# A change to a kernel

A Trainium2 kernel in raw Bass. Each change is traced through the code before it is run; then its result is given, and at the end why.

## The inputs

The reference program's inputs, by name, type and shape:

~~~text
L0_attn_x: float32 [4, 512, 128]
L0_attn_w_kv_down: float32 [128, 128]
L0_attn_w_kv_up: float32 [128, 2048]
L0_attn_w_q: float32 [128, 1024]
L0_attn_w_out: float32 [1024, 128]
L0_ffn_ln1_g: float32 [128]
L0_ffn_ln1_b: float32 [128]
L0_ffn_Wqkv: float32 [128, 384]
L0_ffn_Wproj: float32 [128, 128]
L0_ffn_ln2_g: float32 [128]
L0_ffn_ln2_b: float32 [128]
L0_ffn_Wgate: float32 [128, 8]
L0_ffn_W1: float32 [8, 128, 512]
L0_ffn_b1: float32 [8, 512]
L0_ffn_W2: float32 [8, 512, 128]
L0_ffn_b2: float32 [8, 128]
L1_attn_Wq: float32 [128, 128]
L1_attn_Wk: float32 [128, 128]
L1_attn_Wv: float32 [128, 128]
L1_attn_Wo: float32 [128, 128]
L1_attn_bo: float32 [128]
L1_ffn_w_gate: int32 [384, 128]
L1_ffn_w_up: int32 [384, 128]
L1_ffn_w_down: int32 [128, 384]
~~~

## The kernel

This version passes the check below. Parts that the changes do not touch are left out, as marked.

~~~python
from contextlib import ExitStack
import numpy as np
import concourse.bass as bass
from concourse import mybir
F32 = mybir.dt.float32
F32R = mybir.dt.float32r
BF16 = mybir.dt.bfloat16
I32 = mybir.dt.int32
ALU = mybir.AluOpType
ACT = mybir.ActivationFunctionType
AX_X = mybir.AxisListType.X
P = 128
B, T, C = 4, 512, 128
TILES = T // P
HEADS = 16
HD_A = 64
# ... lines 17 to 22 stand in the diff
HT = HID // P
EPS = 1e-5
GROUP = 4
GROUPS = HEADS // GROUP
# ... lines 27 to 33 stand in the diff
STEPS = ST_TILES + LAG
P_RING = 4
FULL_RING = 4
ST_BANKS = 3
PV_BANKS = 2
# ... lines 39 to 42 left out
STACK_READS = 2 * PIECES
# ... lines 44 to 67 left out
class Tally:
    def __init__(self, sem, per, start=0):
        self.sem, self.per, self.start = sem, per, start
    def at(self, b, k):
        return b * self.per + (self.start + k)
    def after(self, batches, per):
        return Tally(self.sem, per, self.start + batches * self.per)
class Work:
# ... lines 76 to 80 left out
    def first(cls, names, ready, free):
# ... lines 82 to 94 left out
    def wait_copied(self, eng, b, name):
        n = self.index[name]
        t = self.free[n % WORK_BANKS]
        eng.wait_ge(t.sem, t.at(b, n // WORK_BANKS + 1))
    def wait_ready(self, eng, b, name):
        eng.wait_ge(self.ready.sem, self.ready.at(b, self.index[name] + 1))
def first_operands():
    return ["hT", "lat"] + [f"q{h}" for h in range(HEADS)] + [f"v{k}" for k in EARLY_VALUES]
def max_of(n):
    m = n + AHEAD
    return m % ST_TILES, m >= ST_TILES
def attention_names(own, following, tail=()):
    names = []
    for n in range(STEPS):
        m, is_next = max_of(n)
        if n < ST_TILES and not is_next:
            names.append(f"max{m}")
# ... lines 112 to 118 stand in the diff
                names.append("next_turn")
        names += own(n)
        if following is not None:
            names += following(n)
    return names + list(tail) + ["out"]
FIRST_MAXIMA = [f"max{m}" for m in range(AHEAD)] + ["turn0"]
ROTATED = ["q", "qr", "k", "kr"]
# ... lines 126 to 131 left out
def first_following(n):
    names = ["hT"] * (n == TURN_STEP) + ["lat"] * (n == LATENT_STEP)
    names += [f"q{h}" for h in range(HEADS) if query_step(h) == n]
# ... lines 135 to 154 left out
    def at(n):
        names = ["hT"] * (n == TURN_STEP)
        return names + [x for k, x in enumerate(products) if n == OPERAND_STEP + 2 * k]
    return at
def finished(n, per_bank):
# ... lines 160 to 163 left out
    return h // per_bank if h % per_bank == per_bank - 1 else None
def last_tile(use, per_bank):
    h = use * per_bank + per_bank - 1
    return PAIR_TILES * (h // 2) + PAIR_TILES - 2 + h % 2
def division_steps(per_bank):
    at = {}
    for p in range(HEADS // per_bank // 2):
        for k in range(TILES + 1):
            at.setdefault(min(last_tile(2 * p + 1, per_bank) + LAG + 2 + k, STEPS), []).append((p, k))
    return at
def program(nc, x, w_down, w_upv, w_qT, w_kT, w_out, ln1g, ln1b, w_small,
            ln2g, ln2b, w_gate, w1, b1, w2, b2, c_bo, f_gate, f_up, f_down,
            ident_d, mask_d, maskT_d, cos_d, sin_d, sel_d, tri_d, order_d, out):
    with ExitStack() as ctx:
        def sb(name, shape, dt=F32):
            return ctx.enter_context(nc.sbuf_tensor(name, shape, dt))
        def sem(name):
            return ctx.enter_context(nc.semaphore(name))
        work = [ctx.enter_context(nc.psum_tensor(f"work{k}", [P, 512], F32)) for k in range(WORK_BANKS)]
        st = [ctx.enter_context(nc.psum_tensor(f"scores{k}", [P, 512], F32)) for k in range(ST_BANKS)]
# ... lines 184 to 194 left out
        hT = sb("hT", [P, T])
        latent = sb("latent", [P, T])
        yT = sb("yT", [P, HEADS // 2, T])
# ... lines 198 to 200 left out
        sums = sb("sums", [P, 2, T])
        full = sb("full", [P, FULL_RING, 512])
        PH = sb("PH", [P, P_RING, 512], F32R)
        PL = sb("PL", [P, P_RING, 512], F32R)
        MX = sb("MX", [P, 2, TILES, GROUP])
        MR = sb("MR", [P, TILES, GROUP])
        MS = sb("MS", [P, TILES, P], BF16)
        MT = sb("MT", [P, 2, T], BF16)
# ... lines 209 to 219 left out
        QH, QL, QS, KS, W1, W2 = shared(
            [("QH", [P, HEADS, T], F32R), ("QL", [P, HEADS, T], F32R)],
            [("QS", [P, HEADS, T], BF16), ("KS", [P, HEADS, T], BF16),
             ("W1", [P, EXPERTS, FFN], F32), ("W2", [P, EXPERTS * FT, C], F32)])
        VH, VL, VS = shared(
            [("VH", [P, TILES, HEADS, P], F32R), ("VL", [P, TILES, HEADS, HD_A], F32R)],
            [("VS", [P, TILES * GROUPS, BLOCKS], F32R)])
        M, Wv, latN, Wo, latH, latL, piece, cos, rot, sin, WfI, Wf = shared(
            [("M", [P, HEADS, P], F32), ("Wv", [P, HEADS * HD_A], F32), ("latN", [P, T], F32R),
             ("Wo", [P, HEADS // 2, C], F32), ("latH", [P, T], F32R), ("latL", [P, T], F32R)],
            [("piece", [P, 2, PIECES, T], BF16), ("cos", [P, T], F32), ("rot", [P, 2, T], F32), ("sin", [P, T], F32)],
            [("WfI", [P, 3 * HID], I32), ("Wf", [P, 3 * HID], F32)])
        identf = sb("identf", [P, P])
        identb = sb("identb", [P, P], BF16)
        maskb = sb("maskb", [P, P], BF16)
        maskTb = sb("maskTb", [P, P], BF16)
        selb = sb("selb", [P, GROUP, P], BF16)
        trib = sb("trib", [P, P], BF16)
        onesb = sb("onesb", [P, P], BF16)
# ... lines 239 to 244 left out
        bos = bo[:, :].rearrange("p (o c) -> p o c", o=1).to_broadcast([P, TILES, C])
# ... lines 246 to 261 left out
        before = sb("before", [P, TILES + 1, EXPERTS])
        maskb16 = sb("maskb16", [P, TILES, EXPERTS], BF16)
        before16 = sb("before16", [P, TILES, EXPERTS], BF16)
        keep = sb("keep", [P, TILES, EXPERTS])
        ge = sb("ge", [P, TILES, EXPERTS])
# ... lines 267 to 272 stand in the diff
        loaded_b, loaded_moe, loaded_f = sem("loaded_b"), sem("loaded_moe"), sem("loaded_f")
# ... lines 274 to 279 stand in the diff
            def __init__(self, work, **tallies):
                self.work, self.tallies = work, tallies
                self.var, self.rstd, self.normed, self.step = [tallies.get(k) for k in (
                    "var", "rstd", "normed", "step")]
                self.scores, self.probs, self.low, self.pv = [tallies.get(k) for k in (
                    "scores", "probs", "low", "pv")]
                self.y, self.pieces, self.high, self.latents = [tallies.get(k) for k in (
                    "y", "pieces", "high", "latents")]
                self.split, self.spilt, self.stripes, self.done = [tallies.get(k) for k in (
                    "split", "spilt", "stripes", "done")]
                self.inverse, self.rows = [tallies.get(k) for k in ("inverse", "rows")]
# ... lines 291 to 296 stand in the diff
                return cls(work, **{k: Tally(sem(f"{tag}_{k}"), per, start) for k, (per, start) in tallies.items()})
            def then(self, batches, work, **per):
                return Stage(work,
                             **{k: t.after(batches, per.get(k, t.per)) for k, t in self.tallies.items()})
        def attention_phases(tag, work, own, following, last_own, tail, uses, steps, norms=1, last_steps=0, **others):
            first = Stage.first(tag, work, norms=norms, step=(steps + 3, 0), scores=(0, 0),
                                probs=(0, ST_BANKS), low=(0, FULL_RING), pv=(0, P_RING), y=(0, PV_BANKS),
                                inverse=(0, 0), rows=(0, 2 * TILES), pieces=(1, 0),
                                **{k: (per[0], 0) for k, per in others.items()})
            core = dict(scores=ST_TILES, probs=ST_TILES, low=ST_TILES, pv=ST_TILES, y=uses,
                        inverse=uses // 2 * TILES, rows=uses // 2 * TILES)
            loop = first.then(1, work.then(1, attention_names(own, following)), step=steps + 3 * GROUPS + last_steps,
                              pieces=GROUPS, **core, **{k: per[1] for k, per in others.items()})
            last = loop.then(B - 1, loop.work.then(B - 1, attention_names(last_own, None, tail)), step=3 * (GROUPS - 1) + last_steps,
                             pieces=GROUPS - 1, var=0, rstd=0, normed=0, **core,
                             **{k: per[2] for k, per in others.items()})
            return first, loop, last
# ... lines 314 to 322 stand in the diff
                                      first_own, first_following, before_second, FIRST_MAXIMA, HEADS, 3,
                                      high=(HEADS + early + 1, HEADS + early + late + 1, late), latents=(1, 1, 0))
        B0, B1, B2 = small_phases("b", A2.work, ROTATED, before_experts, 2, 15)
        M0 = Stage.first("m", B2.work, step=(M_STEPS, 0), exp=(1, 0), masks=(1, 0), gate=(1, 0), taken=(1, 0),
                         expert=(0, 0), added=(0, PV_BANKS), done=(0, 0))
        M1 = M0.then(1, B2.work.then(1, expert_names(next_routing)), expert=EXPERTS, added=EXPERTS, done=1)
        M2 = M1.then(B - 1, M1.work.then(B - 1, expert_names(third_attention) + FIRST_MAXIMA),
                     step=0, exp=0, masks=0, gate=0, taken=0, var=0, rstd=0, normed=0)
        C0, C1, C2 = small_phases("c", M2.work, ["q", "k"], before_ffn, 1, 9, 1)
        F0 = Stage.first("f", C2.work, step=(3, 0))
        F1 = F0.then(1, C2.work.then(1, FFN_NAMES + ["hT", "out"]))
# ... lines 334 to 339 left out
        def stripes(place):
            at = VS[:, :, 4 * HD_S * place:4 * HD_S * place + GROUP * STRIPE]
# ... lines 342 to 344 left out
        def _(sp):
            for t in A0.work.free:
                sp.sem_inc(t.sem, t.start)
            for s in (A0, B0, C0):
                for t in (s.probs, s.low, s.pv, s.y, s.rows):
                    sp.sem_inc(t.sem, t.start)
            sp.sem_inc(M0.added.sem, M0.added.start)
            sp.sem_inc(fold_free, WORK_BANKS)
            tokens_in = x.rearrange("(t p) c -> p t c", p=P)
            sp.dma_start(X[:, 0:TILES, :], tokens_in[:, 0:TILES, :]).then_inc(loaded_x, 16)
            for dst, src in ((WqT, w_qT.rearrange("(a p) c -> p a c", p=P)),
                             (WkT, w_kT.rearrange("(a p) c -> p a c", p=P))):
                sp.dma_start(dst, src).then_inc(loaded_fold, 16)
            for dst, src in ((identf[:, :], ident_d), (order[:, :, :], order_d)):
                sp.dma_start(dst, src).then_inc(loaded_const, 16)
            sp.dma_start(X[:, TILES:, :], tokens_in[:, TILES:, :]).then_inc(loaded_rest, 16)
            for dst, src in ((Wd[:, :], w_down), (Wv[:, :], w_upv),
                             (Wo[:, :, :], w_out.rearrange("(a p) c -> p a c", p=P))):
                sp.dma_start(dst, src).then_inc(loaded_a, 16)
            for dst, src in ((bo[:, :], c_bo.to_broadcast([P, C])),
                             (ln[:, 0:1], ln1g), (ln[:, 1:2], ln1b), (ln[:, 2:3], ln2g), (ln[:, 3:4], ln2b)):
                sp.dma_start(dst, src).then_inc(loaded_b, 16)
            sp.dma_start(small[:, :, :], w_small.rearrange("(a p) c -> p a c", p=P)).then_inc(loaded_b, 16)
            def spill(s, b):
                for w, home in enumerate((q_pieces, k_pieces)):
# ... lines 370 to 375 stand in the diff
                for r in range(PIECES):
                    rows = slice(r * PIECES * HD_S, (r + 1) * PIECES * HD_S)
                    sp.dma_start(QS[rows, heads, :], q_pieces[heads].rearrange("h g d t -> (g d) h t")
                                 ).then_inc(s.stack[g].sem, 16)
            def stack_keys(s, g):
                heads = slice(GROUP * g, GROUP * g + GROUP)
                for r in range(PIECES):
# ... lines 383 to 422 stand in the diff
                sp.dma_start(out.rearrange("(t p) c -> p t c", p=P)[:, rows, :], X[:, rows, :]).then_inc(stored, 16)
            with sp.Fori(0, B - 1) as b:
                store(F1, b, b)
            store(F2, 0, B - 1)
            sp.wait_ge(stored, 16 * B)
        @block.gpsimd
        def _(pool):
            nc.gpsimd.memset(neghalf[:, :], -0.5).then_inc(setup, 1)
            nc.gpsimd.memset(MS[:, :, :], 0.0).then_inc(setup, 1)
            nc.gpsimd.memset(onesb[:, :], 1.0).then_inc(setup, 1)
            nc.gpsimd.memset(before[:, 0, :], 0.0).then_inc(setup, 1)
            pool.wait_ge(setup, 4)
            for dst, src in ((identb[:, :], ident_d), (maskb[:, :], mask_d), (maskTb[:, :], maskT_d),
                             (selb[:, :, :], sel_d), (trib[:, :], tri_d)):
# ... lines 437 to 440 left out
            def low_part(s, b, n):
                pool.wait_ge(s.probs.sem, s.probs.at(b, n + 1))
                nc.gpsimd.tensor_tensor(PL[:, n % P_RING, :], full[:, n % FULL_RING, :],
                                        PH[:, n % P_RING, :].bitcast(F32), ALU.subtract).then_inc(s.low.sem, 1)
            def attention(s, b, following, norms, norm_step):
                for n in range(ST_TILES):
                    if n == norm_step:
                        for k in range(norms):
                            inverse_root(following, b, k)
                    low_part(s, b, n)
            def stage(phases, norms, following, last_norms, last_norm_step):
                _, loop, last = phases
                with pool.Fori(0, B - 1) as b:
                    attention(loop, b, loop, norms, NORM_STEP)
                attention(last, 0, following, last_norms, last_norm_step)
            inverse_root(A0, 0, 0)
            nc.gpsimd.memset(VH[:, :, :, HD_A:2 * HD_A].bitcast(F32), 1.0).then_inc(ones_filled, 1)
            stage((A0, A1, A2), 1, B0, 2, SECOND_NORM_STEP)
            pool.wait_ge(A2.pv.sem, A2.pv.at(0, ST_TILES))
            nc.gpsimd.memset(VS[:, :, :].bitcast(F32), 0.0).then_inc(zeroed, 1)
            pool.wait_ge(zeroed, 1)
            for place in (2, 3):
                for i in range(TILES):
                    nc.gpsimd.memset(stripes(place)[:, GROUPS * i:GROUPS * (i + 1)].bitcast(F32), 1.0
                                     ).then_inc(zeroed, 1)
            stage((B0, B1, B2), 2, M0, 1, NORM_STEP)
            with pool.Fori(0, B - 1) as b:
                inverse_root(M1, b, 0)
            inverse_root(C0, 0, 0)
            stage((C0, C1, C2), 1, F0, 1, NORM_STEP)
# ... lines 471 to 473 left out
        def _(pe):
# ... lines 475 to 484 left out
            def max_scores(s, b, name, m, passes):
                s.work.wait_free(pe, b, name)
                bank = work[s.work.bank(name)]
                for h, i, c, w in max_tile(m):
                    q, k = passes[0]
                    pe.matmul(bank[:, c:c + w], q(h, i * P, (i + 1) * P), k(h, 0, w), start=True, stop=False)
                    last = pe.matmul(bank[:, c + w - P:c + w], identb[:, :], maskb[:, :], start=False, stop=True)
                last.then_inc(s.work.ready.sem, 1)
            def turn_max(s, b, name, k):
                pe.wait_ge(s.pieces.sem, s.pieces.at(b, k))
                s.work.wait_free(pe, b, name)
                bank = work[s.work.bank(name)][:, :].bitcast(BF16)
                for i in range(TILES):
                    last = pe.transpose(bank[:, i * P:(i + 1) * P], MS[:, i, :], identb[:, :])
                last.then_inc(s.work.ready.sem, 1)
# ... lines 500 to 515 stand in the diff
                for part, of in ((PH, high), (PH, low), (PL, high)):
                    if of is None:
                        continue
                    if part is PL:
                        pe.wait_ge(s.low.sem, s.low.at(b, n + 1))
                    for h, j, c, w in pair_tile(n):
                        use = h // per_bank
                        first = part is PH and of is high and j == 0 and h % per_bank == 0
                        if first:
                            pe.wait_ge(s.y.sem, s.y.at(b, use - PV_BANKS + 1))
                        final = part is PL and h % per_bank == per_bank - 1 and (j == 2 if h % 2 == 0 else j == 3)
                        block = of(h, j)
                        last = pe.matmul(pv[use % PV_BANKS][0:block.shape[1], T - w:T], block,
                                         part[:, n % P_RING, c:c + w], start=first, stop=final,
                                         skip_group_check=True)
                last.then_inc(s.pv.sem, 1)
            def copied(s, b, names):
                for k in range(WORK_BANKS):
# ... lines 534 to 555 stand in the diff
                                turn_max(s, b, "next_turn", GROUPS)
                    own(n)
                    if following is not None:
                        following(n)
# ... lines 560 to 566 stand in the diff
                for i in range(TILES):
                    pe.wait_ge(s.rows.sem, s.rows.at(b, s.rows.per - TILES + i + 1))
                    for k, (y, w) in enumerate(rows):
                        last = pe.matmul(bank[:, i * C:(i + 1) * C], y[:, i * P:(i + 1) * P], w,
                                         start=k == 0, stop=k == len(rows) - 1)
                last.then_inc(s.work.ready.sem, 1)
            pe.wait_ge(loaded_fold, 16 * 2)
            for h in range(HEADS):
# ... lines 575 to 579 left out
            pe.wait_ge(fold_free, HEADS + WORK_BANKS)
# ... lines 581 to 589 left out
            def operands_ready(s, b):
                copied(s, b, [f"q{h}" for h in range(HEADS)] + [f"v{k}" for k in EARLY_VALUES])
                pe.wait_ge(s.latents.sem, s.latents.at(b, 1))
            queries_h, queries_l = lambda h, c0, c1: QH[:, h, c0:c1], lambda h, c0, c1: QL[:, h, c0:c1]
            latents_h, latents_l = lambda h, c0, c1: latH[:, c0:c1], lambda h, c0, c1: latL[:, c0:c1]
            passes = [(queries_h, latents_h), (queries_l, latents_h), (queries_h, latents_l)]
            next_passes = [(queries_h, lambda h, c0, c1: latN[:, c0:c1])]
            rows = [(yT[:, k, :], Wo[:, k, :]) for k in range(HEADS // 2)]
            high, low = lambda h, j: VH[:, j, h, :], lambda h, j: VL[:, j, h, :]
            def first_attention(s, b, following, beside, tail):
                def own(n):
                    for k in LATE_VALUES:
                        if value_step(k) == n:
                            value(s, b, k)
                    beside(n)
                    if n == LAG + ST_TILES // 2:
                        copied(s, b, [f"v{k}" for k in LATE_VALUES])
                def next_maxima(n):
# ... lines 608 to 614 stand in the diff
            latents(A0, 0)
            for name in first_operands()[2:]:
                if name == "v0":
                    A0.work.wait_copied(pe, 0, "lat")
                (query if name[0] == "q" else value)(A0, 0, int(name[1:]))
# ... lines 620 to 622 left out
            first_maxima(A0, passes)
            pe.wait_ge(ones_filled, 1)
            with pe.Fori(0, B - 1) as b:
                def following(n):
# ... lines 627 to 630 left out
                    for h in range(HEADS):
# ... lines 632 to 643 left out
                    last = pe.matmul(work[s.work.bank("v")][:, i * C:(i + 1) * C], hT[:, i * P:(i + 1) * P], wv,
                                     start=True, stop=True)
                last.then_inc(s.work.ready.sem, 1)
            def stacked(s, b, groups):
                for g in groups:
# ... lines 649 to 655 stand in the diff
                    def own(n):
                        if n == 0:
                            small_values(s, b, wv)
                        beside(n)
                        if n == LAG:
                            s.work.wait_copied(pe, b, "v")
# ... lines 662 to 671 stand in the diff
                            turn_h(loop, b)
                        for k, (name, w) in enumerate(products):
                            if n == OPERAND_STEP + 2 * k:
                                if k == 0:
                                    loop.work.wait_copied(pe, b, "hT")
# ... lines 677 to 682 stand in the diff
                s.work.wait_free(pe, b, "logits")
                for i in range(TILES):
                    last = pe.matmul(work[s.work.bank("logits")][:, i * EXPERTS:(i + 1) * EXPERTS],
                                     hT[:, i * P:(i + 1) * P], Wg[:, :], start=True, stop=True)
                last.then_inc(s.work.ready.sem, 1)
            def count(s, b):
# ... lines 689 to 692 left out
                pe.matmul(bank, onesb[:, :], before16[:, :, :].rearrange("p i e -> p (i e)"), start=False, stop=True
# ... lines 694 to 707 left out
            def experts(s, b, following):
# ... lines 709 to 723 left out
                        last.then_inc(s.work.ready.sem, 1)
                    following(e)
                    if e >= 1:
                        expert_out(s, b, e - 1)
# ... lines 728 to 733 stand in the diff
                for k, (name, w) in enumerate(second_products):
                    if n == SECOND_OPERAND_STEP + 2 * k:
                        if k == 0:
                            B0.work.wait_copied(pe, 0, "hT")
                        product(B0, 0, name, w, hT[:, :])
            def second_maxima():
                stacked(B0, 0, range(GROUPS))
                first_maxima(B0, stacks)
            pe.wait_ge(loaded_b, 16 * 6)
            first_attention(A2, 0, None, second_operands, second_maxima)
            def first_routing(n):
                if n == TURN_STEP:
                    turn_h(M0, 0)
                if n == LOGITS_STEP:
# ... lines 748 to 753 stand in the diff
            with pe.Fori(0, B - 1) as b:
                def routing(e):
                    if e == 1:
                        turn_h(M1, b)
# ... lines 758 to 764 left out
            def before_third():
                def following(e):
                    if e == 1:
                        turn_h(C0, 0)
                    if e == 2:
                        C0.work.wait_copied(pe, 0, "hT")
                    for k, (name, w) in enumerate(third_products):
                        if e == 2 + k:
                            product(C0, 0, name, w, hT[:, :])
                experts(M2, 0, following)
                stacked(C0, 0, range(GROUPS))
                first_maxima(C0, stacks)
# ... lines 777 to 779 left out
            small_attention((C0, C1, C2), third_products, CWv, CWo, before_third, first_ffn)
            C2.work.wait_copied(pe, 0, "hT")
# ... lines 782 to 803 left out
        def _(act):
# ... lines 805 to 808 left out
            def exponential(s, b, n, scale):
                act.wait_ge(s.scores.sem, s.scores.at(b, n + 1))
                act.wait_ge(s.low.sem, s.low.at(b, n - FULL_RING + 1))
# ... lines 812 to 815 left out
            def copy(s, b, name, dst, src=None):
                s.work.wait_ready(act, b, name)
                nc.scalar.activation(dst, bank(s, name)[:, :] if src is None else src, ACT.Copy
                                     ).then_inc(free(s, name), 1)
            def take_out(s, b, use, per_bank):
                half = slice(HD_A * (use % 2), HD_A * (use % 2 + 1))
                act.wait_ge(s.pv.sem, s.pv.at(b, last_tile(use, per_bank) + 1))
# ... lines 823 to 826 left out
            def attention(s, b, scale, per_bank, more):
                for n in range(STEPS + 1):
                    if n < ST_TILES:
                        exponential(s, b, n, scale)
                    use = finished(n - LAG - 1, per_bank)
                    if use is not None:
                        take_out(s, b, use, per_bank)
                    more(n)
            for h in range(HEADS):
                act.wait_ge(folded, h + 1)
                nc.scalar.activation(M[:, h, :], work[h % WORK_BANKS][:, 0:P], ACT.Copy).then_inc(fold_free, 1)
            def high_part(s, b, name, dst, src):
                s.work.wait_ready(act, b, name)
                nc.scalar.activation(dst, src, ACT.Copy).then_inc(s.high.sem, 1)
# ... lines 841 to 845 left out
            def latent_high(s, b):
                s.work.wait_copied(act, b, "lat")
                nc.scalar.activation(latH[:, :], latent[:, :], ACT.Copy).then_inc(s.high.sem, 1)
# ... lines 849 to 856 left out
            with act.Fori(0, B - 1) as b:
                def more(n):
# ... lines 859 to 861 left out
                    for h in range(HEADS):
# ... lines 863 to 869 left out
                attention(A1, b, HD_A ** -0.5, 1, more)
            def small_values(s, b):
                s.work.wait_ready(act, b, "v")
                src = bank(s, "v")[:, :].rearrange("p (g h d) -> p g h d", h=GROUP, d=HD_S)
                nc.scalar.activation(stripes(0), src, ACT.Copy).then_inc(s.stripes.sem, 1)
# ... lines 875 to 881 left out
            def small(phases, rope, beside):
                _, loop, last = phases
                with act.Fori(0, B - 1) as b:
                    def more(n):
                        if n == 0:
                            small_values(loop, b)
                        if n == TURN_STEP:
                            small_hT(loop, b, rope)
                    attention(loop, b, HD_S ** -0.5, GROUP, more)
                def own(n):
# ... lines 892 to 894 left out
                attention(last, 0, HD_S ** -0.5, GROUP, own)
# ... lines 896 to 919 left out
            def before_second(n):
                late_value(A2, 0, n)
                if n == SECOND_TURN_STEP:
                    small_hT(B0, 0, True)
            act.wait_ge(loaded_b, 16 * 6)
            attention(A2, 0, HD_A ** -0.5, 1, before_second)
            act.wait_ge(loaded_moe, 16 * 5)
            act.wait_ge(zeroed, 1 + 2 * TILES)
            small((B0, B1, B2), True, first_routing)
# ... lines 929 to 936 left out
            def before_third(e):
                if e == 1:
                    small_hT(C0, 0, False)
# ... lines 940 to 943 left out
            small((C0, C1, C2), False, first_ffn)
# ... lines 945 to 955 left out
        def _(dve):
            v = nc.vector
            class Steps:
# ... lines 959 to 964 left out
                def end(self):
                    assert self.n == self.s.step.per, (self.s.step.sem, self.n)
# ... lines 967 to 987 left out
            def row_maxima(s, b, name, m):
                s.work.wait_ready(dve, b, name)
                src, g = bank(s, name), m // GROUP_TILES
                blocks = max_tile(m)
                if len(blocks) == 2 and blocks[0][3] == blocks[1][3]:
                    h, i, _, w = blocks[0]
                    last = v.tensor_reduce(MX[:, g % 2, i, h % GROUP:h % GROUP + 2],
                                           src[:, :].rearrange("p (h k) -> p h k", h=2), AX_X, ALU.max, negate=True)
                else:
                    for h, i, c, w in blocks:
                        last = v.tensor_reduce(MX[:, g % 2, i, h % GROUP:h % GROUP + 1], src[:, c:c + w], AX_X,
                                               ALU.max, negate=True)
                last.then_inc(free(s, name), 1)
            def split_maxima(s, b, step, g, prefix):
                for m in range(GROUP_TILES * (g + 1) - 3, GROUP_TILES * (g + 1)):
                    s.work.wait_copied(dve, b, f"{prefix}{m}")
                mx = MX[:, g % 2]
                p1, p2, p3 = [MS[:, :, 32 * k:32 * k + GROUP] for k in range(PIECES)]
# ... lines 1006 to 1009 left out
            def turned(s, b, name, g):
                s.work.wait_ready(dve, b, name)
                v.tensor_copy(MT[:, g % 2, :], bank(s, name)[:, :].bitcast(BF16)[:, 0:T]).then_inc(free(s, name), 1)
# ... lines 1013 to 1023 left out
            def first_maxima(s, step):
                for m in range(AHEAD):
                    row_maxima(s, 0, f"max{m}", m)
                split_maxima(s, 0, step, 0, "max")
                turned(s, 0, "turn0", 0)
            def attention(s, b, step, per_bank, own, following):
                divisions = division_steps(per_bank)
                for n in range(STEPS + 1):
                    if n < ST_TILES:
                        m, is_next = max_of(n)
                        if not is_next:
                            row_maxima(s, b, f"max{m}", m)
# ... lines 1036 to 1048 stand in the diff
                        following(n)
                    for p, k in divisions.get(n, []):
                        divide(s, b, p, k)
            def batch(a, b):
# ... lines 1053 to 1057 left out
            class Lows:
                def __init__(self, s, b):
                    self.s, self.b, self.n = s, b, 0
                def wait(self):
                    self.n += 1
                    dve.wait_ge(self.s.high.sem, self.s.high.at(self.b, self.n))
# ... lines 1064 to 1071 left out
            def value_low(s, b, lows, k):
                high, low = first_values(k)
                lows.wait()
                v.tensor_tensor(low, bank(s, f"v{k}")[:, :].rearrange("p (h c) -> p h c", c=HD_A),
                                high.bitcast(F32), ALU.subtract).then_inc(free(s, f"v{k}"), 1)
# ... lines 1077 to 1093 left out
            with dve.Fori(0, B - 1) as b:
                s, step, lows = A1, Steps(A1, b), Lows(A1, b)
                def following(n):
# ... lines 1097 to 1100 left out
                    for h in range(HEADS):
# ... lines 1102 to 1106 left out
                attention(s, b, step, 1, lambda n: late_value(s, b, lows, n), following)
# ... lines 1108 to 1121 left out
            def stripes_low(s, b):
                dve.wait_ge(s.stripes.sem, s.stripes.at(b, 1))
                src = bank(s, "v")[:, :].rearrange("p (g h d) -> p g h d", h=GROUP, d=HD_S)
                v.tensor_tensor(stripes(1), src, stripes(0).bitcast(F32), ALU.subtract).then_inc(free(s, "v"), 1)
# ... lines 1126 to 1131 left out
            def rotated(s, b, step, w):
                name, turn = (("q", "qr"), ("k", "kr"))[w]
# ... lines 1134 to 1136 left out
                s.work.wait_ready(dve, b, turn)
                v.tensor_tensor(rot[:, 1, :], bank(s, turn)[:, :], sin[:, :], ALU.mult).then_inc(free(s, turn), 1)
                s.work.wait_copied(dve, b, name)
                s.work.wait_copied(dve, b, turn)
                step(v.tensor_tensor(qk, rot[:, 0, :], rot[:, 1, :], ALU.add))
                split_operand(s, b, step, w)
            step, lows, b_step = Steps(A2, 0), Lows(A2, 0), Steps(B0, 0)
            def before_second(n):
                late_value(A2, 0, lows, n)
                if n == SECOND_NORM_STEP:
                    second_norms(B0, 0, b_step, X[:, 0:TILES, :])
                if n == SECOND_OPERAND_STEP:
                    dve.wait_ge(loaded_rot, 32)
                for w in range(2):
                    if n == SECOND_OPERAND_STEP + 4 * w + 2:
                        rotated(B0, 0, b_step, w)
            attention(A2, 0, step, 1, before_second, None)
            first_maxima(B0, b_step)
# ... lines 1155 to 1162 left out
            with dve.Fori(0, B - 1) as b:
                s, step = B1, Steps(B1, b)
# ... lines 1165 to 1171 left out
                attention(s, b, step, GROUP, lambda n: own_stripes(s, b, n), following)
# ... lines 1173 to 1175 left out
            def spread(row):
                return row.rearrange("p (i o) -> p i o", o=1).to_broadcast([P, TILES, EXPERTS])
# ... lines 1178 to 1214 left out
            def add_expert(s, b, e):
                dve.wait_ge(s.expert.sem, s.expert.at(b, e + 1))
                for i in range(TILES):
                    last = v.scalar_tensor_tensor(acc[:, i, :], pv[e % PV_BANKS][:, i * C:(i + 1) * C],
# ... lines 1219 to 1237 left out
            step, m_step = Steps(B2, 0), Steps(M0, 0)
            def first_routing(n):
                own_stripes(B2, 0, n)
# ... lines 1241 to 1250 left out
            attention(B2, 0, step, GROUP, first_routing, None)
            B2.work.wait_ready(dve, 0, "out")
            v.tensor_tensor(batch(U, B - 1), batch(U, B - 1), tokens(B2, "out"), ALU.add
                            ).then_inc(free(B2, "out"), 1)
            B2.work.wait_copied(dve, 0, "out")
# ... lines 1256 to 1281 left out
            step = Steps(C0, 0)
            def before_third(e):
                if e == 0:
                    layernorm(C0, 0, step, 0, X[:, 0:TILES, :], H).then_inc(C0.normed.sem, 1)
                for w in range(2):
                    if e == 3 + w:
                        plain(C0, 0, step, w)
            experts(M2, 0, lambda a: batch(a, B - 1), before_third)
            dve.wait_ge(M2.done.sem, M2.done.at(0, 1))
            first_maxima(C0, step)
            step.end()
            with dve.Fori(0, B - 1) as b:
                s, step = C1, Steps(C1, b)
# ... lines 1295 to 1300 left out
                attention(s, b, step, GROUP, lambda n: own_stripes(s, b, n), following)
# ... lines 1302 to 1305 left out
            step, f_step = Steps(C2, 0), Steps(F0, 0)
            def first_ffn(n):
                own_stripes(C2, 0, n)
# ... lines 1309 to 1314 left out
            attention(C2, 0, step, GROUP, first_ffn, None)
            C2.work.wait_ready(dve, 0, "out")
            step(v.tensor_tensor(batch(X, B - 1), batch(X, B - 1), bos, ALU.add))
            v.tensor_tensor(batch(X, B - 1), batch(X, B - 1), tokens(C2, "out"), ALU.add
                            ).then_inc(free(C2, "out"), 1)
            C2.work.wait_copied(dve, 0, "out")
# ... lines 1321 to 1336 left out
def constants():
# ... lines 1338 to 1340 left out
    sel = np.zeros((P, GROUP, P), np.float32)
    for k in range(PIECES):
        for j in range(GROUP):
            sel[32 * k + j, j, :] = 1
    inv_freq = np.float32(1.0) / np.float32(10000.0) ** (np.arange(0, HD_S, 2, dtype=np.float32) / np.float32(HD_S))
    ang = np.arange(T, dtype=np.float32)[None, :] * inv_freq.astype(np.float32)[:, None]
# ... lines 1347 to 1350 left out
    return dict(ident=ident, mask=mask, maskT=mask.T, cos=cos, sin=sin, sel=sel, tri=tri, order=order.astype(np.float32))
def kernel(**inputs):
# ... lines 1353 to 1357 left out
    hd = HEADS * HD_A
    qkv = a["L0_ffn_Wqkv"].reshape(C, HEADS, 3 * HD_S)
# ... lines 1360 to 1362 left out
    def twice(w):
        w = w.reshape(GROUPS, 1, C // GROUPS, C)
        return np.concatenate([w, w], axis=1).reshape(2 * C, C)
    data = {
        "x": a["L0_attn_x"].reshape(B * T, C),
        "w_down": a["L0_attn_w_kv_down"], "w_upv": up[:, hd:],
        "w_qT": a["L0_attn_w_q"].T, "w_kT": up[:, :hd].T, "w_out": a["L0_attn_w_out"],
# ... lines 1370 to 1376 left out
        "b1": a["L0_ffn_b1"].reshape(EXPERTS * FT, P).T,
        "w2": a["L0_ffn_W2"].reshape(EXPERTS * FFN, C), "b2": a["L0_ffn_b2"],
        "c_bo": a["L1_attn_bo"].reshape(1, C),
        "f_gate": a["L1_ffn_w_gate"].T, "f_up": a["L1_ffn_w_up"].T, "f_down": a["L1_ffn_w_down"].T,
# ... lines 1381 to 1387 left out
    for name, value in data.items():
        value = np.ascontiguousarray(value)
        arrays[f"in_{name}"] = value
        args.append(nc.dram_tensor(f"in_{name}", value.shape, _mybir.dt.from_np(value.dtype),
                                   kind="ExternalInput").ap())
    args.append(nc.dram_tensor("out_0", (B * T, C), F32, kind="ExternalOutput").ap())
    program(nc, *args)
    r = _run(nc, [arrays], core_ids=[0])
    return r.results[0]["out_0"].reshape(B, T, C)
~~~

## The check

Each version is built for the chip and then run in the instruction-level simulator with its race detector on. The run must end, and the outputs must be finite and agree with the reference within bounds. A version can fail by a data race, a semaphore race, a deadlock, NaN or inf, wrong values, a read of memory that it has not written, or a refusal by the build. The simulator fills memory that was never written with NaN and refuses most reads of bytes that still belong to an earlier tile.

## Change 1, to the kernel above

~~~diff
--- before.py
+++ after.py
@@ -17,6 +17,7 @@
 HD_S = C // HEADS
 PIECES = 3
 STACK = PIECES * PIECES * HD_S
+SHIFTED = STACK + PIECES
 EXPERTS, FFN, CAP = 8, 512, 512
 FT = FFN // P
 HID = 384
@@ -27,7 +28,9 @@
 PAIR_TILES = 5
 ST_TILES = HEADS // 2 * PAIR_TILES
 GROUP_TILES = GROUP // 2 * PAIR_TILES
-AHEAD = 13
+AHEAD = 16
+SPLIT_STEP = 2 * GROUP_TILES - AHEAD
+TURN_MAX_STEP = SPLIT_STEP + 1
 CONSTS, TABLES = 2, 5
 M_STEPS = 26
 LAG = 3
@@ -112,7 +115,7 @@
         if n < ST_TILES and is_next and following is not None:
             names.append(f"next_max{m}")
         g = n // GROUP_TILES + 1
-        if n < ST_TILES and n % GROUP_TILES == GROUP_TILES - 2:
+        if n < ST_TILES and n % GROUP_TILES == TURN_MAX_STEP:
             if g < GROUPS:
                 names.append(f"turn{g}")
             elif following is not None:
@@ -267,6 +270,7 @@
         geT = sums[0:EXPERTS, 0, :].rearrange("e (i c) -> e i c", c=P)
         q_pieces = nc.dram_tensor("q_pieces", [HEADS, PIECES, HD_S, T], BF16).ap()
         k_pieces = nc.dram_tensor("k_pieces", [HEADS, 2 * PIECES - 1, HD_S, T], BF16).ap()
+        max_pieces = nc.dram_tensor("max_pieces", [GROUPS, PIECES, GROUP, T], BF16).ap()
         loaded_x, loaded_rest, loaded_fold = sem("loaded_x"), sem("loaded_rest"), sem("loaded_fold")
         loaded_a, loaded_const = sem("loaded_a"), sem("loaded_const")
         loaded_tables, loaded_rot = sem("loaded_tables"), sem("loaded_rot")
@@ -274,6 +278,7 @@
         setup, ones_filled = sem("setup"), sem("ones_filled")
         folded, fold_free = sem("folded"), sem("fold_free")
         zeroed = sem("zeroed")
+        key_ones = sem("key_ones")
         stored = sem("stored")
         ffn_weights = sem("ffn_weights")
         class Stage:
@@ -291,6 +296,8 @@
                 self.exp, self.masks, self.gate, self.taken, self.expert, self.added = [tallies.get(k) for k in (
                     "exp", "masks", "gate", "taken", "expert", "added")]
                 self.stack = [tallies.get(f"stack{g}") for g in range(GROUPS)]
+                self.maxima_out = tallies.get("maxima_out")
+                self.peaks = [tallies.get(f"peaks{g}") for g in range(GROUPS)]
             @classmethod
             def first(cls, tag, work, norms=1, **others):
                 tallies = {"var": (norms, 0), "rstd": (norms, 0), "normed": (1, 0), **others}
@@ -314,9 +321,12 @@
         def small_phases(tag, work, products, last_own, norms, steps, last_steps=0):
             spills = 16 * (3 * PIECES - 1)
             stacks = {f"stack{g}": (16 * STACK_READS, 16 * STACK_READS, 0) for g in range(GROUPS)}
+            peaks = {f"peaks{g}": (16 * (g == 0), 16, 16 * (g > 0)) for g in range(GROUPS)}
+            sent = 16 * PIECES
             return attention_phases(tag, work, small_own, small_following(products), last_own, (), GROUPS, steps,
                                     norms, last_steps, split=(2, 2, 0), spilt=(spills, spills, 0),
-                                    stripes=(0, 1, 1), **stacks)
+                                    stripes=(0, 1, 1), maxima_out=(sent, GROUPS * sent, (GROUPS - 1) * sent),
+                                    **stacks, **peaks)
         early, late = len(EARLY_VALUES), len(LATE_VALUES)
         A0, A1, A2 = attention_phases("a", Work.first(first_operands() + FIRST_MAXIMA, sem("product_ready"),
                                                       [sem(f"bank{k}_free") for k in range(WORK_BANKS)]),
@@ -370,6 +380,7 @@
                     sp.wait_ge(s.split.sem, s.split.at(b, w + 1))
                     for place in range(home.shape[1]):
                         sp.dma_start(home[:, place], piece[:, w, place % PIECES, :]).then_inc(s.spilt.sem, 16)
+            def landed(s, b):
                 sp.wait_ge(s.spilt.sem, s.spilt.at(b, s.spilt.per))
             def stack_queries(s, g):
                 heads = slice(GROUP * g, GROUP * g + GROUP)
@@ -383,40 +394,66 @@
                     rows = slice(r * PIECES * HD_S, (r + 1) * PIECES * HD_S)
                     sp.dma_start(KS[rows, heads, :], k_pieces[heads, r:r + PIECES].rearrange("h g d t -> (g d) h t")
                                  ).then_inc(s.stack[g].sem, 16)
-            def spill_and_stack(s, b):
+            def shift(s, b, name, g, k):
+                s.work.wait_copied(sp, b, name)
+                for r in range(PIECES):
+                    sp.dma_start(max_pieces[g, r], MT[32 * r:32 * r + GROUP, g % 2, :]).then_inc(s.maxima_out.sem, 16)
+                sp.wait_ge(s.maxima_out.sem, s.maxima_out.at(b, 16 * PIECES * k))
+                sp.dma_start(QS[STACK:SHIFTED, GROUP * g:GROUP * g + GROUP, :], max_pieces[g]
+                             ).then_inc(s.peaks[g].sem, 16)
+            def restack(s, b, g):
+                sp.wait_ge(s.scores.sem, s.scores.at(b, GROUP_TILES * (g + 1)))
+                stack_queries(s, g)
+                stack_keys(s, g)
+            def following_stacks(s, b):
+                shift(s, b, "turn1", 1, 1)
                 spill(s, b)
-                for g in range(GROUPS):
-                    sp.wait_ge(s.scores.sem, s.scores.at(b, GROUP_TILES * (g + 1)))
-                    stack_queries(s, g)
-                    stack_keys(s, g)
+                shift(s, b, "turn2", 2, 2)
+                landed(s, b)
+                restack(s, b, 0)
+                restack(s, b, 1)
+                shift(s, b, "turn3", 3, 3)
+                restack(s, b, 2)
+                shift(s, b, "next_turn", 0, GROUPS)
+                restack(s, b, 3)
             sp.wait_ge(A2.scores.sem, A2.scores.at(0, 1))
             for dst, src in ((cos[:, :], cos_d), (sin[:, :], sin_d)):
                 sp.dma_start(dst, src).then_inc(loaded_rot, 16)
             spill(B0, 0)
+            landed(B0, 0)
             for g in range(GROUPS):
                 sp.wait_ge(A2.scores.sem, A2.scores.at(0, PAIR_TILES * (g + 1)))
                 stack_queries(B0, g)
             for g in range(GROUPS):
                 sp.wait_ge(A2.scores.sem, A2.scores.at(0, PAIR_TILES * (GROUPS + g + 1)))
                 stack_keys(B0, g)
+            ones = onesb[0:PIECES, :].rearrange("p (o c) -> p o c", o=1).to_broadcast([PIECES, HEADS * TILES, P])
+            sp.dma_start(KS[STACK:SHIFTED, :, :].rearrange("p h (i c) -> p (h i) c", c=P), ones).then_inc(key_ones, 16)
+            shift(B0, 0, "turn0", 0, 1)
             for dst, src in ((Wg[:, :], w_gate), (W1[:, :, :], w1.rearrange("e d f -> d e f")),
                              (b1s[:, :, :], b1.rearrange("p (e f) -> p e f", e=EXPERTS)),
                              (W2[:, :, :], w2.rearrange("(a p) c -> p a c", p=P)), (b2s[:, :], b2)):
                 sp.dma_start(dst, src).then_inc(loaded_moe, 16)
             with sp.Fori(0, B - 1) as b:
-                spill_and_stack(B1, b)
+                following_stacks(B1, b)
+            for g in range(1, GROUPS):
+                shift(B2, 0, f"turn{g}", g, g)
             sp.wait_ge(B2.scores.sem, B2.scores.at(0, ST_TILES))
             spill(C0, 0)
+            landed(C0, 0)
             for g in range(GROUPS):
                 stack_queries(C0, g)
                 stack_keys(C0, g)
+            shift(C0, 0, "turn0", 0, 1)
             with sp.Fori(0, B - 1) as b:
-                spill_and_stack(C1, b)
+                following_stacks(C1, b)
             sp.wait_ge(C2.spilt.sem, C2.spilt.at(0, 0))
             for dst, src in ((WfI[:, 0:HID], f_gate), (WfI[:, HID:2 * HID], f_up),
                              (WfI[:, 2 * HID:3 * HID].rearrange("p (a c) -> p a c", c=C),
                               f_down.rearrange("(a p) c -> p a c", p=P))):
                 sp.dma_start(dst, src).then_inc(loaded_f, 16)
+            for g in range(1, GROUPS):
+                shift(C2, 0, f"turn{g}", g, g)
             def store(s, b, to):
                 s.work.wait_copied(sp, b, "out")
                 rows = bass.ds(to * TILES, TILES)
@@ -500,16 +537,20 @@
             def scores(s, b, n, passes):
                 g = n // GROUP_TILES
                 if g > 0 and n % GROUP_TILES == 0:
-                    s.work.wait_copied(pe, b, f"turn{g}")
+                    if s.high is None:
+                        pe.wait_ge(s.peaks[g].sem, s.peaks[g].at(b, s.peaks[g].per))
+                    else:
+                        s.work.wait_copied(pe, b, f"turn{g}")
                 pe.wait_ge(s.probs.sem, s.probs.at(b, max(n - ST_BANKS + 1, 0)))
                 bank = st[n % ST_BANKS]
                 for h, j, c, w in pair_tile(n):
                     q0 = j * P
                     for k, (q, key) in enumerate(passes):
                         pe.matmul(bank[:, c:c + w], key(h, q0, q0 + P), q(h, q0, q0 + w), start=k == 0, stop=False)
-                    pe.matmul(bank[:, c:c + P], identb[:, :], maskTb[:, :], start=False, stop=False)
-                    last = pe.matmul(bank[:, c:c + w], selb[:, h % GROUP, :], MT[:, g % 2, q0:q0 + w],
-                                     start=False, stop=True)
+                    last = pe.matmul(bank[:, c:c + P], identb[:, :], maskTb[:, :], start=False, stop=s.high is None)
+                    if s.high is not None:
+                        last = pe.matmul(bank[:, c:c + w], selb[:, h % GROUP, :], MT[:, g % 2, q0:q0 + w],
+                                         start=False, stop=True)
                 last.then_inc(s.scores.sem, 1)
             def values(s, b, n, high, low, per_bank):
                 pe.wait_ge(s.probs.sem, s.probs.at(b, n + 1))
@@ -534,22 +575,27 @@
                     there = [name for name in names if s.work.bank(name) == k]
                     if there:
                         s.work.wait_copied(pe, b, there[-1])
+            def maxima_in_place(s, b, name):
+                if s.high is not None:
+                    s.work.wait_copied(pe, b, name)
+            def peaks_in_place(s, b):
+                pe.wait_ge(s.peaks[0].sem, s.peaks[0].at(b, s.peaks[0].per))
             def first_maxima(s, passes):
                 for m in range(AHEAD):
                     max_scores(s, 0, f"max{m}", m, passes)
                 turn_max(s, 0, "turn0", 1)
-                s.work.wait_copied(pe, 0, "turn0")
-            def attention(s, b, passes, high, low, per_bank, own, following, next_maxima):
+                maxima_in_place(s, 0, "turn0")
+            def attention(s, b, passes, of_maxima, high, low, per_bank, own, following, next_maxima):
                 for n in range(STEPS):
                     if n < ST_TILES:
                         scores(s, b, n, passes)
                         m, is_next = max_of(n)
                         if not is_next:
-                            max_scores(s, b, f"max{m}", m, passes)
+                            max_scores(s, b, f"max{m}", m, of_maxima)
                         elif following is not None:
                             max_scores(s, b, f"next_max{m}", m, next_maxima(n))
                         g = n // GROUP_TILES + 1
-                        if n % GROUP_TILES == GROUP_TILES - 2:
+                        if n % GROUP_TILES == TURN_MAX_STEP:
                             if g < GROUPS:
                                 turn_max(s, b, f"turn{g}", g)
                             elif following is not None:
@@ -560,7 +606,7 @@
                     if n >= LAG:
                         values(s, b, n - LAG, high, low, per_bank)
                 if following is not None:
-                    s.work.wait_copied(pe, b, "next_turn")
+                    maxima_in_place(s, b, "next_turn")
             def output(s, b, rows):
                 s.work.wait_free(pe, b, "out")
                 bank = work[s.work.bank("out")]
@@ -608,7 +654,7 @@
                     if n + AHEAD == ST_TILES:
                         copied(s, b, [f"q{h}" for h in range(HEADS) if query_step(h) < n])
                     return next_passes
-                attention(s, b, passes, high, low, 1, own, following, next_maxima)
+                attention(s, b, passes, passes, high, low, 1, own, following, next_maxima)
                 tail()
                 output(s, b, rows)
             turn_h(A0, 0)
@@ -649,7 +695,6 @@
                     pe.wait_ge(s.stack[g].sem, s.stack[g].at(b, s.stack[g].per))
             def small_attention(phases, products, wv, wo, before, beside_last):
                 first, loop, last = phases
-                passes = stacks
                 rows = [(yT[:, k, :], wo[:, k, :]) for k in range(2)]
                 high = lambda h, j: VS[:, j * GROUPS + h // GROUP, h % GROUP * P:(h % GROUP + 1) * P]
                 def small(s, b, following, beside):
@@ -662,10 +707,11 @@
                     def next_maxima(n):
                         if (n + AHEAD) % GROUP_TILES == 0:
                             stacked(s, b, [(n + AHEAD - ST_TILES) // GROUP_TILES])
-                        return passes
-                    attention(s, b, passes, high, None, GROUP, own, following, next_maxima)
+                        return stacks
+                    attention(s, b, shifted, stacks, high, None, GROUP, own, following, next_maxima)
                     output(s, b, rows)
                 before()
+                peaks_in_place(first, 0)
                 with pe.Fori(0, B - 1) as b:
                     def following(n):
                         if n == TURN_STEP:
@@ -677,6 +723,7 @@
                                 product(loop, b, name, w, hT[:, :])
                     small(loop, b, following, lambda n: None)
                     stacked(loop, b, range(GROUPS))
+                    peaks_in_place(loop, b)
                 small(last, 0, None, beside_last)
             def logits(s, b):
                 s.work.wait_copied(pe, b, "hT")
@@ -728,6 +775,7 @@
                 expert_out(s, b, EXPERTS - 1)
             second_products = tuple(zip(ROTATED, (BWq, BWqr, BWk, BWkr)))
             stacks = [(lambda h, c0, c1: QS[0:STACK, h, c0:c1], lambda h, c0, c1: KS[0:STACK, h, c0:c1])]
+            shifted = [(lambda h, c0, c1: QS[0:SHIFTED, h, c0:c1], lambda h, c0, c1: KS[0:SHIFTED, h, c0:c1])]
             def second_operands(n):
                 if n == SECOND_TURN_STEP:
                     turn_h(B0, 0)
@@ -748,6 +796,7 @@
                     logits(M0, 0)
                 if n == COUNT_STEP:
                     count(M0, 0)
+            pe.wait_ge(key_ones, 16)
             pe.wait_ge(loaded_moe, 16 * 5)
             small_attention((B0, B1, B2), second_products, BWv, BWo, lambda: None, first_routing)
             routed(M0, 0)
@@ -1036,13 +1085,13 @@
                         elif following is not None:
                             row_maxima(s, b, f"next_max{m}", m)
                         g = n // GROUP_TILES + 1
-                        if g < GROUPS and n % GROUP_TILES == GROUP_TILES - 3:
+                        if g < GROUPS and n % GROUP_TILES == SPLIT_STEP:
                             split_maxima(s, b, step, g, "max")
-                        if g < GROUPS and n % GROUP_TILES == GROUP_TILES - 2:
+                        if g < GROUPS and n % GROUP_TILES == TURN_MAX_STEP:
                             turned(s, b, f"turn{g}", g)
-                        if following is not None and n == ST_TILES - 3:
+                        if following is not None and g == GROUPS and n % GROUP_TILES == SPLIT_STEP:
                             split_maxima(s, b, step, 0, "next_max")
-                        if following is not None and n == ST_TILES - 2:
+                        if following is not None and g == GROUPS and n % GROUP_TILES == TURN_MAX_STEP:
                             turned(s, b, "next_turn", 0)
                     own(n)
                     if following is not None:
~~~

### Trace

1. Hunks in order.
- Constants: `SHIFTED` = 72+3 = 75. `AHEAD` 13→16, `SPLIT_STEP` = 20-16 = 4, `TURN_MAX_STEP` = 5.
- `attention_names`: turn names move from step residue 8 to 5.
- DRAM `max_pieces` [4,3,4,512] BF16, semaphore `key_ones`, tallies `maxima_out` and `peaks0..3`.
- SP: `spill` split from `landed`; `shift`, `restack`, `following_stacks`; a ones DMA into `KS[72:75]`; shifts for B0, B2, C0, C2.
- PE `scores`: small stages wait for `peaks`, drop the `selb` matmul and contract 75 rows; maxima keep 72 rows.
- PE `first_maxima` and `attention`: `maxima_in_place`, `peaks_in_place`, the argument `of_maxima`, the wait on `key_ones`.
- DVE: split at residue 4, turn at residue 5.

2. Ring MX, two slots. `max_of(n)` gives m=n+16. First maxima cover m=0..15: group 0 in slot 0, m=10..15 in slot 1. At n=3, m=19 completes group 1; at n=4, m=20 starts group 2 in slot 0, then group 1 is split. Slot 0 was already split in `first_maxima`. At n=14 m=30 enters slot 1, split at n=4. At n=24 `next_max0` enters slot 0, split at n=14. At n=34 `next_max10` enters slot 1, split at n=24, and then group 0 is split. No slot is overwritten before its split.

3. Names. The split at n=4 waits for max17, max18, max19. Does the loop's table hold them? It starts at m=16, so yes. The following split waits for next_max7..9, made at n=31..33. PE traces scores, max, turn, own, following, and the table lists the same order. `next_turn` lands at n=35, with `pieces` count 4.

4. Tallies. `maxima_out` = (48, 192, 144). In the loop the waits are 48+192b+48k for k=1..4, and 12 DMAs of 16 make 192. The last stage starts at 624 and waits 672, 720, 768. Each shift waits for all three of its own `maxima_out` DMAs before the next shift issues, so other increments cannot fill a count. `peaks0`: 16 first, then 32+16b at the loop end. `peaks1..3`: 16b+16, then 64 in the last stage. All agree.

5. Values. `selb` added MT[32k+j] for k=0..2. `shift` writes `max_pieces[g, r]` from `MT[32r:32r+4]`, then QS row 72+r, head 4g+j takes piece r of row j. The KS rows are one, so the product adds the same three negative pieces. DRAM [3,4,512] matches the QS slice. The read follows a full wait on `maxima_out`, which the Trainium skill's DMA page requires, since DMAs on one queue are not ordered.

6. Ones. The source is `onesb[0:3]` repeated 64 times over 128 columns; the destination merges h (step 512) with i (step 128). Both are BF16, and a source may repeat. KS covers QH heads 8..15; the preceding loop waits for 40 A2 scores. Who orders `onesb` with SP? Pool waits for `setup` 4 before its `low` increments, ACT waits for `low`, PE for `probs`, SP for A2 scores. PE waits for `key_ones` before B. `restack` writes rows 0..71 only, so the ones survive into C.

7. MT reuse. May `turned` for g+2 overwrite MT while a DMA reads slot g%2? PE passed `peaks[g]` at scores 10g; its transpose for g+2 comes at 10(g+1)+5 and DVE waits for it. For `next_turn`, PE passed `peaks[2]` at n=20. For turn2 of the next batch, `peaks_in_place(loop, b)` precedes. Ordered. `max_pieces` reuse closes by the same waits.

8. QS rows 72..74. Group g is rewritten after turn g of the next batch is copied, a transpose issued after all scores of group g in the previous one; matmuls complete in program order. Group 0 is rewritten after `next_turn`, n=35, long after scores 9. `restack` waits for 10(g+1) scores, and maxima of that group are earlier still.

9. PSUM group. The mask matmul now ends the score tile, with stop on c:c+P only. Are the other columns a fault? `last_mm` behaves as flag 0 on the chip, and `max_scores` likewise stops only the block's last 128 columns before DVE reads all of it. The mask runs before the next block's start clears bits, so its sum stays. K=75 from partition 0 is legal.

10. next_max15 at n=39 reads head 6 of the next batch, while `copied` at n=24 names only queries with `query_step(h) < n`. Is a later query unordered? With at most 8-3-2 = 3 work banks, a name three places on waits for that bank's copy; a query a few steps before n=39 is covered. `query_step` and `LATENT_STEP` are left out, and they also decide whether latN is ready three steps sooner.

11. SP order against PE. The loop runs shift turn1 (n=5), spill (both splits), shift turn2 (n=15), landed, restacks 0 and 1, shift turn3 (n=25), restack 2 (30 scores), shift next_turn (n=35), restack 3. PE needs `peaks1` at n=10, `peaks2` at 20, stack0 at 24, `peaks3` at 30, stack1 at 34. Restack 1 needs 20 scores, restack 2 needs 30; both are met in time. The one condition is that both splits fall before scores 20, since spill sits in front of shift turn2. `OPERAND_STEP` is left out.

12. Work ring with moved turns. In `before_second`, `rotated` reads q two steps after PE made it. If B's loop does the same from step s and a turn fell at s+1 or s+2, the turn or maximum three places after q would wait for q, while DVE reaches q only after that name: a cycle. The same holds for k at s+5 and s+6. Turns are now at 5, 15, 25, 35. Whether s collides rests on the omitted `OPERAND_STEP`; no printed line shows a collision.

13. First and last stages. `shift(B0, 0, "turn0", 0, 1)` waits for DVE's `first_maxima(B0)`, which the printed lines place ahead of ACT's wait on `loaded_moe`. B2 and C2 shift groups 1..3 only, and group 0 came from the loop. `C2.spilt.at(0,0)` is covered by the `landed` calls. In A, `s.high` is set, so the old waits and the `selb` matmul remain.

14. Weighing. Rings, tallies, addresses and reuse orders all close. What remains is a possible cycle over omitted step constants (steps 11 and 12), not shown by any line. The riskiest new access is the DMA into `QS[72:75]` read by `scores`, closed by `pe.wait_ge(s.peaks[g].sem, ...)` and, for group 0, by `peaks_in_place`. The forecast is a pass, with deadlock the main alternative.

Verdict before the run: it passes the check (chance of passing: 70 in 100).

### Result

The version passed the check.

## Why change 1 passed

A near version deadlocked:

~~~text
DeadlockException: Deadlock detected!
simulate(): machine quiescent with 58 timeline(s) still parked — deadlock:
  core 0 I-11962: parked on SemWait { wait: SyncWait { sync_type: semaphore, id: 109, ant_name: Some("loaded_f"), wait_mode: sem_ge_imm, wait_value: Some(48), wait_reg: None }, receive_overhead_ns: 7 }
  core 0 I-1236: parked on SemWait { wait: SyncWait { sync_type: semaphore, id: 176, ant_name: Some("c_probs"), wait_mode: sem_ge_imm, wait_value: Some(137), wait_reg: None }, receive_overhead_ns: 35 }
[cut]
~~~

From that version to this one:

~~~diff
--- before.py
+++ after.py
@@ -448,6 +448,4 @@
             with sp.Fori(0, B - 1) as b:
                 following_stacks(C1, b)
-            for g in range(1, GROUPS):
-                shift(C2, 0, f"turn{g}", g, g)
             sp.wait_ge(C2.spilt.sem, C2.spilt.at(0, 0))
             for dst, src in ((WfI[:, 0:HID], f_gate), (WfI[:, HID:2 * HID], f_up),
@@ -455,4 +453,6 @@
                               f_down.rearrange("(a p) c -> p a c", p=P))):
                 sp.dma_start(dst, src).then_inc(loaded_f, 16)
+            for g in range(1, GROUPS):
+                shift(C2, 0, f"turn{g}", g, g)
             def store(s, b, to):
                 s.work.wait_copied(sp, b, "out")
~~~

The most fragile place is the SP queue in the last C stage. SP runs its waits in program order, so a wait placed ahead of the three `loaded_f` DMAs holds them back. Each `shift(C2, 0, f"turn{g}", g, g)` begins with `s.work.wait_copied(sp, b, name)`; PE issues those turns at steps 5, 15 and 25 of C2. In this version the DMAs come first, behind only `sp.wait_ge(C2.spilt.sem, C2.spilt.at(0, 0))`, which C2's attention does not feed. The shifts follow, and PE's wait on `peaks[g]` is then met.

The near version put the shifts first. I-11962 waits for `loaded_f` at 48, all three DMAs. I-1236 waits for `c_probs` at 137. C2 starts at 3 + 3*40 = 123, so that is its 14th exponential, needed by scores step 16, by values of tile 13 and by Pool's low part of tile 13. Turn 3 comes only at step 25. SP therefore could not pass the turn 3 shift to issue the loads, while the attention likely stood behind the `loaded_f` wait. The message does not name the engines, and the waiting line is not printed, so the exact pair is likely. The rule, from the code and the message: loads that a stage's own progress needs may not queue behind waits on that stage's later steps.

The trace in hindsight. The forecast was right. The tallies, ring slots and reuse orders of steps 2 to 8 recount correctly. The trace missed the place the near version exposes: step 13 lists the C2 shifts and the `spilt` wait but never asks whether the `loaded_f` DMAs stand before those shifts. Its reason for the B0 shift is also thin, since it sets a DVE event against an ACT wait on another queue. Steps 10, 11 and 12 rest on left-out step constants; the pass settles in the simulator that no cycle or race arises there, and the stop flag doubt of step 9 as far as the simulator goes. Chip behaviour: not run.

To carry over. When waits on a stage's later steps are added to an in-order issuing queue, check every load behind them on that queue: if anything in the same stage needs the load before those steps, the load has to be issued ahead of those waits, or from another queue that does not wait on those steps.
